# A change to a kernel

A Trainium2 kernel in raw Bass. Each change is traced through the code before it is run; then its result is given, and at the end why.

## The inputs

From the reference program:

~~~python
kernel_name = 'mk_prb_d1_jaxref_r8_c2b5ee'
~~~

The reference program's inputs, by name, type and shape:

~~~text
L0_attn_x: float32 [16, 256, 128]
L0_attn_Wq: float32 [128, 128]
L0_attn_bq: float32 [128]
L0_attn_Wk: float32 [128, 128]
L0_attn_bk: float32 [128]
L0_attn_Wv: float32 [128, 128]
L0_attn_bv: float32 [128]
L0_attn_Wq2: float32 [128, 128]
L0_attn_bq2: float32 [128]
L0_attn_Wk2: float32 [128, 128]
L0_attn_bk2: float32 [128]
L0_attn_Wv2: float32 [128, 128]
L0_attn_bv2: float32 [128]
L0_attn_Wo: float32 [128, 128]
L0_attn_bo: float32 [128]
L0_attn_gamma: float32 [128]
L0_attn_beta: float32 [128]
L0_ffn_wg: float32 [64, 128]
L0_ffn_shared_w1: float32 [768, 128]
L0_ffn_shared_w2: float32 [128, 384]
L0_ffn_expert_w1: float32 [64, 768, 128]
L0_ffn_expert_w2: float32 [64, 128, 384]
~~~

## The kernel

This version passes the check below. Parts that the changes do not touch are left out, as marked.

~~~python
import concourse.bass as bass
from concourse import mybir
from contextlib import ExitStack
def since(count):
    return max(count, 0) if isinstance(count, int) else count
def moments(eng, s, t, mean, var, step, k, eps, done):
    ALU = mybir.AluOpType
    t0, t1, t2 = t[:, 0, :], t[:, 1, :], t[:, 2, :]
    eng.tensor_tensor(t0, s[:, :, 1], s[:, :, 4], ALU.add).then_inc(step, 1)
    eng.tensor_tensor(t1, s[:, :, 1], s[:, :, 4], ALU.subtract).then_inc(step, 1)
    eng.tensor_tensor(t2, s[:, :, 2], s[:, :, 5], ALU.add).then_inc(step, 1)
    eng.wait_ge(step, k + 3)
    eng.tensor_scalar(mean, t0, 0.5, None, ALU.mult).then_inc(step, 1)
    eng.scalar_tensor_tensor(t1, t1, 0.25, t1, ALU.mult, ALU.mult).then_inc(step, 1)
    eng.wait_ge(step, k + 5)
    eng.scalar_tensor_tensor(t2, t2, 1.0 / 128, t1, ALU.mult, ALU.add).then_inc(step, 1)
    eng.wait_ge(step, k + 6)
    eng.tensor_scalar(var, t2, eps, None, ALU.add).then_inc(done, 1)
def block_kernel(nc, x, wqT, wkT, wvT, wq2, wk2, wv2, wo, bq, bk, bv, bq2, bk2, bv2, bo, gamma, beta,
                 wgT, shared_w, expert_w, ident_d, upper_d, before_d, slot_d, cols_d, block4_d, jrow_d,
                 earlier_d, head_d, out):
    fp32, fp16, bf16, i32 = mybir.dt.float32, mybir.dt.float16, mybir.dt.bfloat16, mybir.dt.int32
    ALU, ACT, AX = mybir.AluOpType, mybir.ActivationFunctionType, mybir.AxisListType
    P = 128
    B, L, D = x.shape
    T = B * L
    NT = T // P
    TB = L // P
    E = wgT.shape[1]
    M = 4
    NG = E // M
    CAP, TOPK = 160, 8
    REST = CAP - P
    FC = expert_w.shape[2] // P // 3
    ROW = D + E
    H, DH = 16, D // 16
    NGP = NG + 2
    EPS_LN, EPS_ATT, EPS_QK = 1e-5, 1e-3, 1e-6
    F32_EPS = 1.1920929e-07
    NC_X = 4
    TC = NT // NC_X
    assert NG == B and M * NT == P and P + REST == CAP
    ctx = ExitStack()
    with ctx:
        def sb(name, shape, dt=fp32):
            return ctx.enter_context(nc.sbuf_tensor(name, shape, dt))
        def sem(name):
            return ctx.enter_context(nc.semaphore(name))
        def dram(name, shape, dt=fp32):
            return nc.dram_tensor(name, shape, dt, kind="Internal").ap()
        xng = dram("xng", [T + P, ROW])
        cum_d = dram("cum_d", [E, NT, P], fp16)
        acc = dram("acc", [T + P, D])
        ident = sb("ident", [P, P])
        upper_f, upper = sb("upper_f", [P, P]), sb("upper", [P, P], bf16)
        before_f, before = sb("before_f", [P, P]), sb("before", [P, P], fp16)
        slot_f, slot = sb("slot_f", [P, CAP]), sb("slot", [P, CAP], fp16)
        cols = sb("cols", [P, 8])
        block4 = sb("block4", [P, M])
        jrow = sb("jrow", [P, M + 1])
        earlier, head = sb("earlier", [P, P]), sb("head", [P, P])
        ones, half = sb("ones", [P, P]), sb("half", [P, 8])
# ... lines 63 to 97 left out
        ohr = sb("ohr", [P, M, REST], fp16)
        thr, cnt, tok, hit = (sb(n, [P, M + 1]) for n in ("thr", "cnt", "tok", "hit"))
        le = sb("le", [P, M + 1, P], fp16)
        v_all = sb("v_all", [P, NGP, M + 1])
        idx_all = sb("idx_all", [P, NGP, M + 1], i32)
        idx_g, idx_s = sb("idx_g", [P, M + 1], i32), sb("idx_s", [P, M + 1], i32)
        gath = sb("gath", [P, M + 1, ROW])
        ew = [sb(f"ew{m}", [P, 9 * P]) for m in range(M)]
        xe = sb("xe", [P, M, CAP])
        si, ac = sb("si", [P, 2, FC, CAP]), sb("ac", [P, 2, FC, CAP])
        wr_t, wrest = sb("wr_t", [P, M]), sb("wrest", [P, 1])
        ys = sb("ys", [P, M + 2, D])
        vrep, eq, dup_t = sb("vrep", [P, P]), sb("eq", [P, P]), sb("dup_t", [P, P])
        dup, first, vr = sb("dup", [P, 1]), sb("first", [P, 1]), sb("vr", [P, 1])
        u1, eu, f = (sb(n, [P, TB, 2 * D]) for n in ("u1", "eu", "f"))
        vT = sb("vT", [P, L])
        S_s, qk = sb("S_s", [P, D]), sb("qk", [P, TB, D])
# ... lines 115 to 118 left out
        bank = [ctx.enter_context(nc.psum_tensor(f"bank{i}", [P, 512], fp32)) for i in range(8)]
# ... lines 120 to 134 left out
        gate_c, wt_c, gw_ready, wrest_c = sem("gate_c"), sem("wt_c"), sem("gw_ready"), sem("wrest_c")
        h2_ready = sem("h2_ready")
        waited, waited_sp = sem("waited"), sem("waited_sp")
        gw_out = [sem(f"gw_out{s}") for s in range(2)]
        cump_ready, cum_ready = sem("cump_ready"), sem("cum_ready")
        cum_out = [sem(f"cum_out{s}") for s in range(2)]
        cum_in, tab_zero, cntf_done = sem("cum_in"), sem("tab_zero"), sem("cntf_done")
        base_mm, base_done, jb_done = sem("base_mm"), sem("base_done"), sem("jb_done")
        oh_ready, tab_mm, tab_step, idx_ready = (sem(n) for n in ("oh_ready", "tab_mm", "tab_step", "idx_ready"))
        idxg_c, idxs_c = sem("idxg_copied"), sem("idxs_copied")
        g_in = [sem(f"gathered{m}") for m in range(M + 1)]
        w_in = [sem(f"expert_in{m}") for m in range(M)]
        s_shw = sem("shared_in")
        xeP, xe_done, wrest_done = sem("xe_psum"), sem("xe_done"), sem("wrest_done")
        h_ready, si_ready, ac_ready, y_ready, y_used = (sem(n) for n in
            ("h_ready", "silu_ready", "act_ready", "y_ready", "y_used"))
        ys_ready, s_sc = sem("ys_ready"), [sem(f"scattered{m}") for m in range(M + 1)]
        vrep_ready, vrepT_ready, eq_step, idxs_ready, sum_mm, ysum_ready = (sem(n) for n in
            ("vrep_ready", "vrepT_ready", "eq_step", "idxrest_ready", "sum_mm", "ysum_ready"))
# ... lines 154 to 167 left out
        Y, R, X, A = (bank[3], bank[4]), bank[5], bank[6], bank[7]
        UNITS = M
        NCONST, NATT_IN, NZERO = 9, 17, 7
        ORDER_G = (M, 0, 1, 2, 3)
        def hview(u, which, n):
            return bank[(2 * u + 1 - which) % 3][:, 0:FC * n].rearrange("p (c n) -> p c n", c=FC)
# ... lines 174 to 210 left out
            def store_residual(a):
                sp.wait_ge(res_step, 5 * a + 5)
                sp.sem_inc(waited_sp, 1)
                sp.dma_start(res_st[a, :, :, :], x_sb[:, bass.ds(TB * a, TB), :]).then_inc(res_out, 16)
# ... lines 215 to 228 left out
            def loads(g):
                for m in range(M):
                    sp.wait_ge(y_ready, UNITS * g + 1 + m)
                    sp.sem_inc(waited_sp, 1)
                    sp.dma_start(ew[m][:, :], expert_w[M * g + M + m, :, :]).then_inc(w_in[m], 16)
# ... lines 234 to 237 left out
        def _(pool):
# ... lines 239 to 258 left out
            def attention_rstd(a):
                pool.wait_ge(v2_ready, a + 1)
                pool.tensor_tensor(m2[:, 5, :], m2[:, 4, :], half[:, 0:TB], ALU.pow).then_inc(r2_ready, 1)
# ... lines 262 to 277 left out
                pool.wait_ge(gw_out[s], 16 * B // 2)
            pool.wait_ge(zero_out, 16 * NZERO)
            added_to = (out, acc)
            def gather(g, m):
                pool.wait_ge(idx_ready, g + 1)
                pool.wait_ge(g_in[m], 16 * g)
                pool.sem_inc(waited, 1)
                pool.tensor_copy(idx_g[:, m:m + 1], idx_all[:, g, m:m + 1]).then_inc(idxg_c, 1)
                pool.wait_ge(idxg_c, (M + 1) * g + ORDER_G.index(m) + 1)
                pool.sem_inc(waited, 1)
                pool.indirect_dma_start(out=gath[:, m, :], out_offset=None, in_=xng,
                                        in_offset=bass.IndirectOffsetOnAxis(ap=idx_g[:, m:m + 1], axis=0)
                                        ).then_inc(g_in[m], 16)
            def scatter(g, m):
                prev = {0: 4, 1: 3, 2: 0, 3: 1, 4: 2}[m]
                pool.wait_ge(s_sc[prev], 16 * (g + (1 if prev < m else 0)))
                pool.wait_ge(s_sc[m], 16 * g)
                if m < M:
                    pool.sem_inc(waited, 1)
                    pool.tensor_copy(idx_s[:, m:m + 1], idx_all[:, g, m:m + 1]).then_inc(idxs_c, 1)
                    pool.wait_ge(idxs_c, M * g + m + 1)
                    pool.wait_ge(ys_ready, (M + 1) * g + m + 1)
                    src = ys[:, m, :]
                else:
                    pool.wait_ge(idxs_ready, g + 1)
                    pool.wait_ge(ysum_ready, g + 1)
                    src = ys[:, M + 1, :]
                pool.sem_inc(waited, 1)
                pool.indirect_dma_start(out=added_to[m % 2], out_offset=bass.IndirectOffsetOnAxis(ap=idx_s[:, m:m + 1], axis=0),
                                        in_=src, in_offset=None, compute_op=ALU.add).then_inc(s_sc[m], 16)
            def group(g, last):
                if not last:
                    pool.wait_ge(wrest_done, g + 1)
                    pool.wait_ge(xeP, (M + 1) * g + 2)
                    gather(g + 1, M)
                for m in range(M):
                    scatter(g, m)
                    if not last:
                        gather(g + 1, m)
                scatter(g, M)
            for m in ORDER_G:
                gather(0, m)
            pool.wait_ge(res_out, 16 * B)
            group(0, False)
            with pool.Fori(1, NG - 1) as g:
                group(g, False)
            group(NG - 1, True)
            for m in range(M + 1):
                pool.wait_ge(s_sc[m], 16 * NG)
            pool.dma_start(out[0:T, :].rearrange("(p r) d -> p (r d)", p=P), acc[0:T, :].rearrange("(p r) d -> p (r d)", p=P),
                           max_dma_last_dim=4096, accum_op=ALU.add).then_inc(out_sem, 16)
            pool.wait_ge(out_sem, 16)
        @block.scalar
        def _(act):
# ... lines 332 to 336 left out
            act.dma_start(out[T:T + P, :], zeros[:, 0:D]).then_inc(zero_out, 16)
            act.dma_start(xng[T:T + P, :], zeros[:, 0:ROW]).then_inc(zero_out, 16)
            def shared_silu(a, k):
                act.wait_ge(sh_h2, 2 * a + k + 1)
                act.activation(si[:, k, :, 0:P], hview(k, 1, P), ACT.Silu).then_inc(sh_si, 1)
            def step(b, s, attend):
                a = None if not attend else b - 1 if b is not None else B - 1
# ... lines 344 to 362 left out
                if b is not None:
                    act.wait_ge(cump_ready, b + 1)
                    act.wait_ge(cum_out[s], 16 * ((b - s) // 2 if isinstance(b, int) else ring_i))
                    act.activation(cum[:, s, :, :], RT[0:E, 0:L].rearrange("e (j t) -> e j t", j=TB),
                                   ACT.Copy).then_inc(cum_ready, 1)
                if attend:
                    act.wait_ge(oTp_ready, a + 1)
                    act.wait_ge(z_ready, a)
                    act.activation(oT_s[:, :], A1[:, 0:L], ACT.Copy).then_inc(oT_done, 1)
            step(0, 0, False)
            step(1, 1, True)
# ... lines 374 to 377 left out
            def silu(g, u):
                act.wait_ge(h2_ready, UNITS * g + u + 1)
                act.activation(si[:, u % 2, :, :], hview(u, 1, CAP), ACT.Silu).then_inc(si_ready, 1)
            def xe_copy(g, k):
                act.wait_ge(xeP, (M + 1) * g + max(k, 1) + 1)
                if k == 0:
                    act.wait_ge(h_ready, UNITS * g)
                    act.activation(xe[:, :, P:CAP], X[:, 0:P].rearrange("p (m r) -> p m r", m=M),
                                   ACT.Copy).then_inc(xe_done, 1)
                else:
                    r = 1 if k == 1 else 0
                    act.activation(xe[:, k - 1, 0:P], X[:, r * P:(r + 1) * P], ACT.Copy).then_inc(xe_done, 1)
            def group(g):
                xe_copy(g, 0)
                xe_copy(g, 1)
                silu(g, 0)
                xe_copy(g, 2)
                silu(g, 1)
                xe_copy(g, 3)
                silu(g, 2)
                xe_copy(g, 4)
                silu(g, 3)
            group(0)
            with act.Fori(1, NG) as g:
                group(g)
        @block.vector
        def _(dve):
            dve.memset(ones[:, :], 1.0).then_inc(set_done, 1)
            dve.memset(zeros[:, :], 0.0).then_inc(zdone, 1)
            for c in range(NC_X):
# ... lines 408 to 428 left out
            def shared_act(a, k):
                dve.wait_ge(sh_si, 2 * a + k + 1)
                dve.wait_ge(sh_h, 2 * a + k + 1)
                dve.wait_ge(sh_y, 2 * a)
                dve.tensor_tensor(ac[:, k, :, 0:P], si[:, k, :, 0:P], hview(k, 0, P), ALU.mult).then_inc(sh_ac, 1)
            def finish_scale(a):
                dve.wait_ge(v2_ready, a + 1)
                for j in range(TB):
                    dve.scalar_tensor_tensor(yg[:, j, :], y[:, j, :], m2[:, 3, j:j + 1], gamma_b[:, :], ALU.subtract, ALU.mult).then_inc(res_step, 1)
            def finish_rstd(a):
                dve.wait_ge(res_step, 5 * a + 2)
                dve.wait_ge(r2_ready, a + 1)
                for j in range(TB):
                    dve.tensor_scalar(yg[:, j, :], yg[:, j, :], m2[:, 5, j:j + 1], None, ALU.mult).then_inc(res_step, 1)
            def finish_add(a):
                xg = x_sb[:, bass.ds(TB * a, TB), :]
                dve.wait_ge(res_step, 5 * a + 4)
                dve.wait_ge(y_used, a + 1)
                dve.tensor_tensor(xg, xg, yg[:, :, :], ALU.add).then_inc(res_step, 1)
# ... lines 448 to 548 left out
            dve.wait_ge(base_mm, 1)
            dve.tensor_copy(base[:, :], bank[5][:, 0:NGP]).then_inc(base_done, 1)
            dve.wait_ge(cntf_done, 1)
            dve.tensor_tensor(nxt[:, :], bank[5][:, 0:NGP], cnt_f[:, :], ALU.add).then_inc(base_done, 1)
            dve.wait_ge(base_done, 2)
            for m in range(M):
                dve.tensor_scalar(jb[:, :, m, 1], base[:, :], block4[:, m:m + 1], None, ALU.mult).then_inc(jb_done, 1)
            dve.tensor_copy(jb[:, :, M, 1], base[:, :]).then_inc(jb_done, 1)
            dve.tensor_copy(jb[:, :, :, 0], jrow[:, :].unsqueeze(1).to_broadcast([P, NGP, M + 1])).then_inc(jb_done, 1)
            def table_hot(q):
                dve.wait_ge(tab_mm, q)
                dve.tensor_scalar(ge[:, :], slot[:, :], base[:, bass.ds(q, 1)], None, ALU.is_ge).then_inc(oh_ready, 1)
                dve.wait_ge(oh_ready, 3 * q + 1)
                dve.scalar_tensor_tensor(oh[:, :], slot[:, :], nxt[:, bass.ds(q, 1)], ge[:, :], ALU.is_lt, ALU.mult).then_inc(oh_ready, 1)
                dve.wait_ge(oh_ready, 3 * q + 2)
                dve.tensor_tensor(ohr[:, :, :], oh[:, P:CAP].unsqueeze(1).to_broadcast([P, M, REST]),
                                  block4[:, :].unsqueeze(2).to_broadcast([P, M, REST]), ALU.mult).then_inc(oh_ready, 1)
            def table_tokens(q):
                N = 8
                small = X[:, P:P + 10].rearrange("p (k a) -> p k a", a=2)
                dve.wait_ge(tab_mm, q + 1)
                dve.wait_ge(idx_ready, q)
                dve.tensor_tensor(thr[:, :], cols[:, 0:M + 1], small[:, :, 1], ALU.subtract).then_inc(tab_step, 1)
                dve.wait_ge(tab_step, N * q + 1)
                dve.tensor_tensor(le[:, 0:M, :], A[:, :].rearrange("p (m t) -> p m t", m=M),
                                  thr[:, 0:M].unsqueeze(2).to_broadcast([P, M, P]), ALU.is_le).then_inc(tab_step, 1)
                dve.tensor_scalar(le[:, M, :], X[:, 0:P], thr[:, M:M + 1], None, ALU.is_le).then_inc(tab_step, 1)
                dve.tensor_scalar(hit[:, :], small[:, :, 0], 0.0, None, ALU.is_gt).then_inc(tab_step, 1)
                dve.wait_ge(tab_step, N * q + 4)
                dve.tensor_reduce(cnt[:, :], le[:, :, :], AX.X, ALU.add).then_inc(tab_step, 1)
                dve.wait_ge(tab_step, N * q + 5)
                dve.scalar_tensor_tensor(tok[:, :], small[:, :, 0], float(P), cnt[:, :], ALU.mult, ALU.add).then_inc(tab_step, 1)
                dve.wait_ge(tab_step, N * q + 6)
                dve.scalar_tensor_tensor(tok[:, :], tok[:, :], cols[:, 6:7], hit[:, :], ALU.subtract, ALU.mult).then_inc(tab_step, 1)
                dve.wait_ge(tab_step, N * q + 7)
                dve.tensor_scalar(v_all[:, q, :], tok[:, :], cols[:, 5:6], None, ALU.add).then_inc(tab_step, 1)
                dve.wait_ge(tab_step, N * q + 8)
                dve.tensor_copy(idx_all[:, q, :], v_all[:, q, :]).then_inc(idx_ready, 1)
            def act_mul(g, u):
                dve.wait_ge(si_ready, UNITS * g + u + 1)
                dve.wait_ge(h_ready, UNITS * g + u + 1)
                dve.wait_ge(y_ready, UNITS * g + max(u - 1, 0))
                dve.tensor_tensor(ac[:, u % 2, :, :], si[:, u % 2, :, :], hview(u, 0, CAP), ALU.mult).then_inc(ac_ready, 1)
            def y_copy(g, m):
                dve.wait_ge(y_ready, UNITS * g + 1 + m)
                dve.wait_ge(s_sc[m], 16 * g)
                r = m % 2
                dve.tensor_scalar(ys[:, m, :], Y[r][:, 0:P], gath[:, m, bass.ds(D + M * g + m, 1)],
                                  None, ALU.mult).then_inc(ys_ready, 1)
            def group(g):
                dve.wait_ge(idx_ready, g + 1)
                dve.tensor_scalar(vrep[:, :], ones[:, :], v_all[:, g, M:M + 1], None, ALU.mult).then_inc(vrep_ready, 1)
                dve.wait_ge(g_in[M], 16 * g + 16)
                dve.tensor_tensor(wr_t[:, :], gath[:, M, bass.ds(D + M * g, M)], block4[:, :], ALU.mult).then_inc(wrest_c, 1)
                dve.wait_ge(wrest_c, g + 1)
                dve.tensor_reduce(wrest[:, :], wr_t[:, :], AX.X, ALU.add).then_inc(wrest_done, 1)
                dve.wait_ge(vrepT_ready, g + 1)
                dve.wait_ge(sum_mm, g)
                dve.tensor_scalar(eq[:, :], R[:, 0:P], v_all[:, g, M:M + 1], None, ALU.is_equal).then_inc(eq_step, 1)
                table_hot(g + 2)
                act_mul(g, 0)
                dve.wait_ge(eq_step, 5 * g + 1)
                dve.tensor_tensor(dup_t[:, :], eq[:, :], earlier[:, :], ALU.mult).then_inc(eq_step, 1)
                dve.wait_ge(eq_step, 5 * g + 2)
                dve.tensor_reduce(dup[:, :], dup_t[:, :], AX.X, ALU.add).then_inc(eq_step, 1)
                dve.wait_ge(eq_step, 5 * g + 3)
                dve.tensor_scalar(first[:, :], dup[:, :], 0.5, None, ALU.is_lt).then_inc(eq_step, 1)
                act_mul(g, 1)
                y_copy(g, 0)
                dve.wait_ge(eq_step, 5 * g + 4)
                dve.scalar_tensor_tensor(vr[:, :], v_all[:, g, M:M + 1], cols[:, 5:6], first[:, :], ALU.subtract, ALU.mult).then_inc(eq_step, 1)
                act_mul(g, 2)
                y_copy(g, 1)
                dve.wait_ge(eq_step, 5 * g + 5)
                dve.wait_ge(s_sc[M], 16 * g)
                dve.tensor_scalar(idx_s[:, M:M + 1], vr[:, :], cols[:, 5:6], None, ALU.add).then_inc(idxs_ready, 1)
                act_mul(g, 3)
                y_copy(g, 2)
                table_tokens(g + 2)
                y_copy(g, 3)
                dve.wait_ge(wrest_done, g + 1)
                dve.tensor_scalar(ys[:, M, :], R[:, 0:P], wrest[:, 0:1], None, ALU.mult).then_inc(ys_ready, 1)
                dve.wait_ge(sum_mm, g + 1)
                dve.wait_ge(s_sc[M], 16 * g)
                dve.tensor_copy(ys[:, M + 1, :], R[:, 0:P]).then_inc(ysum_ready, 1)
            for q in range(2):
                table_hot(q)
                dve.wait_ge(jb_done, M + 2)
                table_tokens(q)
            group(0)
            with dve.Fori(1, NG) as g:
                group(g)
        @block.tensor
        def _(pe):
            pe.wait_ge(s_w, 16 * NATT_IN)
# ... lines 644 to 650 left out
            def shared_up(a, k, sa):
                for half_ in (1, 0):
                    pe.wait_ge(sh_ac, 2 * a)
                    pe.wait_ge(sh_si, 2 * a + (k if half_ == 0 else 0))
                    for c in range(FC):
                        w = shw[:, (half_ * FC + c) * P:(half_ * FC + c + 1) * P]
                        last = pe.matmul(hview(k, half_, P)[:, c, :], w, xT[:, sa, k * P:(k + 1) * P], start=True, stop=True)
                    last.then_inc(sh_h2 if half_ else sh_h, 1)
            def shared_down(a, k):
                pe.wait_ge(sh_ac, 2 * a + k + 1)
                pe.wait_ge(y_used, a)
                for c in range(FC):
                    last = pe.matmul(YS[:, k * P:(k + 1) * P], ac[:, k, c, 0:P], shw[:, (2 * FC + c) * P:(2 * FC + c + 1) * P],
                                     start=(c == 0), stop=(c == FC - 1))
                last.then_inc(sh_y, 1)
# ... lines 666 to 725 left out
            pe.wait_ge(cum_in, 16 * 2 * M)
            pe.matmul(bank[5][:, 0:NGP], before[:, :], cumL[:, :, P - 1], start=True, stop=True).then_inc(base_mm, 1)
            def table(q):
                pe.wait_ge(oh_ready, 3 * q + 3)
                pe.matmul(A[:, :], oh[:, 0:P], cumR[:, q, :, :].rearrange("p m t -> p (m t)"), start=True, stop=True)
                pe.matmul(X[:, P:P + 8], oh[:, 0:P], jb[:, q, 0:M, :].rearrange("p m a -> p (m a)"), start=True, stop=True)
                pe.matmul(X[:, 0:P], ohr[:, :, :].rearrange("p m r -> p (m r)"), cumL[:, q, :], start=True, stop=True)
                pe.matmul(X[:, P + 8:P + 10], ohr[:, :, :].rearrange("p m r -> p (m r)"), jb[:, q, M, :], start=True, stop=True).then_inc(tab_mm, 1)
            def up(g, u):
                pe.wait_ge(ac_ready, UNITS * g + max(u - 1, 0))
                pe.wait_ge(xe_done, (M + 1) * g + u + 2)
                pe.wait_ge(w_in[u], 16 * g + 16)
                for half_ in (1, 0):
                    if half_ == 0:
                        pe.wait_ge(si_ready, UNITS * g + u)
                    for c in range(FC):
                        k = half_ * FC + c
                        last = pe.matmul(hview(u, half_, CAP)[:, c, :], ew[u][:, k * P:(k + 1) * P], xe[:, u, :], start=True, stop=True)
                    last.then_inc(h2_ready if half_ else h_ready, 1)
            def down(g, m):
                r = m % 2
                pe.wait_ge(ac_ready, UNITS * g + m + 1)
                pe.wait_ge(ys_ready, (M + 1) * g + max(m - 1, 0))
                for c in range(FC):
                    pe.matmul(Y[r][:, 0:P], ac[:, r, c, 0:P], ew[m][:, (6 + c) * P:(7 + c) * P],
                              start=(c == 0), stop=(c == FC - 1))
                pe.wait_ge(eq_step, 5 * g + 1)
                for c in range(FC):
                    last = pe.matmul(R[32 * m:32 * m + 32, 0:P], ac[:, r, c, P:CAP], ew[m][:, (6 + c) * P:(7 + c) * P],
                                     start=(c == 0), stop=(c == FC - 1))
                last.then_inc(y_ready, 1)
            def rows_T(g, k):
                if k == 1:
                    pe.wait_ge(g_in[M], 16 * g + 16)
                    pe.wait_ge(g_in[0], 16 * g + 16)
                    pe.transpose(X[:, 0:P], gath[:, M, 0:D], ident[:, :])
                    pe.transpose(X[:, P:2 * P], gath[:, 0, 0:D], ident[:, :]).then_inc(xeP, 2)
                else:
                    pe.wait_ge(g_in[k - 1], 16 * g + 16)
                    pe.wait_ge(xe_done, (M + 1) * g + k)
                    pe.transpose(X[:, 0:P], gath[:, k - 1, 0:D], ident[:, :]).then_inc(xeP, 1)
            def group(g):
                pe.wait_ge(idx_ready, g + 2)
                rows_T(g, 1)
                pe.wait_ge(vrep_ready, g + 1)
                pe.wait_ge(ysum_ready, g)
                pe.transpose(R[:, 0:P], vrep[:, :], ident[:, :]).then_inc(vrepT_ready, 1)
                up(g, 0)
                rows_T(g, 2)
                up(g, 1)
                down(g, 0)
                rows_T(g, 3)
                up(g, 2)
                down(g, 1)
                rows_T(g, 4)
                up(g, 3)
                down(g, 2)
                pe.wait_ge(xe_done, (M + 1) * (g + 1))
                table(g + 2)
                down(g, 3)
                pe.wait_ge(ys_ready, (M + 1) * g + M + 1)
                pe.matmul(R[:, 0:P], eq[:, :], ys[:, M, :], start=True, stop=True).then_inc(sum_mm, 1)
            pe.wait_ge(jb_done, M + 2)
            table(0)
            pe.wait_ge(idx_ready, 1)
            table(1)
            group(0)
            with pe.Fori(1, NG) as g:
                group(g)
_VECTORS = ['bq', 'bk', 'bv', 'bq2', 'bk2', 'bv2', 'bo', 'gamma', 'beta']
def kernel(**inputs):
    import numpy as _np
    import concourse.bacc as _bacc
    from concourse import mybir as _mybir
    from concourse.bass_utils import run_bass_kernel_spmd as _run
    a = {n: _np.asarray(v) for n, v in inputs.items()}
    P, M = 128, 4
    x = a['L0_attn_x']
    B, L, D = x.shape
    NT = B * L // P
    def packed(w1, w2):
        up = _np.swapaxes(w1, -1, -2)
        down = _np.swapaxes(w2, -1, -2)
        c = down.shape[-2] // P
        down = down.reshape(down.shape[:-2] + (c, P, D))
        down = _np.swapaxes(down, -3, -2).reshape(down.shape[:-3] + (P, c * D))
        return _np.concatenate([up, down], axis=-1)
    arrays = {'x': x}
    for n in ('Wq', 'Wk', 'Wv'):
        arrays[n + 'T'] = a['L0_attn_' + n].T
    for n in ('Wq2', 'Wk2', 'Wv2', 'Wo'):
        arrays[n] = a['L0_attn_' + n]
    for n in _VECTORS:
        arrays[n] = a['L0_attn_' + n]
    arrays['wgT'] = a['L0_ffn_wg'].T
    arrays['shared_w'] = packed(a['L0_ffn_shared_w1'], a['L0_ffn_shared_w2'])
    arrays['expert_w'] = packed(a['L0_ffn_expert_w1'], a['L0_ffn_expert_w2'])
    p = _np.arange(P)
    row, col = p[:, None], p[None, :]
    rest = P + p % 32
    cols = _np.stack([p, p, p, p, rest, B * L + p, B * L + p + P, -_np.ones(P)], axis=1)
    block4 = (row // 32 == _np.arange(M)[None, :])
    jrow = _np.concatenate([block4 * (row % 32 + 1), row % 32 + 1], axis=1)
    constants = {
        'ident': row == col,
        'upper': row <= col,
        'before': (row // 32 == col // 32) & (row < col),
        'slots': _np.broadcast_to(_np.arange(160)[None, :], (P, 160)),
        'cols': cols,
        'block4': block4,
        'jrow': jrow,
        'earlier': col < row,
        'head': row // 8 == col // 8,
    }
    for n, v in constants.items():
        arrays['c_' + n] = v.astype(_np.float32)
    nc = _bacc.Bacc("TRN2", target_bir_lowering=False, num_devices=1)
    given, args = {}, []
    for n, v in arrays.items():
        v = _np.ascontiguousarray(v)
        given[f"in_{n}"] = v
        args.append(nc.dram_tensor(f"in_{n}", v.shape, _mybir.dt.from_np(v.dtype), kind="ExternalInput").ap())
    args.append(nc.dram_tensor("out_0", (B * L + P, D), _mybir.dt.float32, kind="ExternalOutput").ap())
    block_kernel(nc, *args)
    r = _run(nc, [given], core_ids=[0])
    return r.results[0]["out_0"][:B * L].reshape(B, L, D)
~~~

## The check

Each version is built for the chip and then run in the instruction-level simulator with its race detector on. The run must end, and the outputs must be finite and agree with the reference within bounds. A version can fail by a data race, a semaphore race, a deadlock, NaN or inf, wrong values, a read of memory that it has not written, or a refusal by the build. The simulator fills memory that was never written with NaN and refuses most reads of bytes that still belong to an earlier tile.

## Change 1, to the kernel above

~~~diff
--- before.py
+++ after.py
@@ -98,17 +98,17 @@
         ohr = sb("ohr", [P, M, REST], fp16)
         thr, cnt, tok, hit = (sb(n, [P, M + 1]) for n in ("thr", "cnt", "tok", "hit"))
         le = sb("le", [P, M + 1, P], fp16)
+        nar = sb("nar", [P, P + 2 * (M + 1)])
         v_all = sb("v_all", [P, NGP, M + 1])
-        idx_all = sb("idx_all", [P, NGP, M + 1], i32)
-        idx_g, idx_s = sb("idx_g", [P, M + 1], i32), sb("idx_s", [P, M + 1], i32)
-        gath = sb("gath", [P, M + 1, ROW])
+        idx_g, idx_s = sb("idx_g", [P, 2, M + 1], i32), sb("idx_s", [P, 2, M + 1], i32)
+        gath = sb("gath", [P, 2, M + 1, ROW])
         ew = [sb(f"ew{m}", [P, 9 * P]) for m in range(M)]
-        xe = sb("xe", [P, M, CAP])
+        xe = sb("xe", [P, 2, M, CAP])
         si, ac = sb("si", [P, 2, FC, CAP]), sb("ac", [P, 2, FC, CAP])
-        wr_t, wrest = sb("wr_t", [P, M]), sb("wrest", [P, 1])
+        wr_t, wrest = sb("wr_t", [P, M]), sb("wrest", [P, 2])
         ys = sb("ys", [P, M + 2, D])
-        vrep, eq, dup_t = sb("vrep", [P, P]), sb("eq", [P, P]), sb("dup_t", [P, P])
-        dup, first, vr = sb("dup", [P, 1]), sb("first", [P, 1]), sb("vr", [P, 1])
+        vrep, eq, dup_t = sb("vrep", [P, P]), sb("eq", [P, 2, P]), sb("dup_t", [P, P])
+        dup, first_, vr = sb("dup", [P, 1]), sb("first", [P, 1]), sb("vr", [P, 1])
         u1, eu, f = (sb(n, [P, TB, 2 * D]) for n in ("u1", "eu", "f"))
         vT = sb("vT", [P, L])
         S_s, qk = sb("S_s", [P, D]), sb("qk", [P, TB, D])
@@ -141,7 +141,7 @@
         cum_in, tab_zero, cntf_done = sem("cum_in"), sem("tab_zero"), sem("cntf_done")
         base_mm, base_done, jb_done = sem("base_mm"), sem("base_done"), sem("jb_done")
         oh_ready, tab_mm, tab_step, idx_ready = (sem(n) for n in ("oh_ready", "tab_mm", "tab_step", "idx_ready"))
-        idxg_c, idxs_c = sem("idxg_copied"), sem("idxs_copied")
+        idxs_c, nar_done, rest_done = sem("idxs_copied"), sem("narrow_copied"), sem("rest_scaled")
         g_in = [sem(f"gathered{m}") for m in range(M + 1)]
         w_in = [sem(f"expert_in{m}") for m in range(M)]
         s_shw = sem("shared_in")
@@ -278,50 +278,59 @@
                 pool.wait_ge(gw_out[s], 16 * B // 2)
             pool.wait_ge(zero_out, 16 * NZERO)
             added_to = (out, acc)
-            def gather(g, m):
-                pool.wait_ge(idx_ready, g + 1)
-                pool.wait_ge(g_in[m], 16 * g)
-                pool.sem_inc(waited, 1)
-                pool.tensor_copy(idx_g[:, m:m + 1], idx_all[:, g, m:m + 1]).then_inc(idxg_c, 1)
-                pool.wait_ge(idxg_c, (M + 1) * g + ORDER_G.index(m) + 1)
-                pool.sem_inc(waited, 1)
-                pool.indirect_dma_start(out=gath[:, m, :], out_offset=None, in_=xng,
-                                        in_offset=bass.IndirectOffsetOnAxis(ap=idx_g[:, m:m + 1], axis=0)
+            def gather(g, p, m):
+                pool.indirect_dma_start(out=gath[:, p, m, :], out_offset=None, in_=xng,
+                                        in_offset=bass.IndirectOffsetOnAxis(ap=idx_g[:, p, m:m + 1], axis=0)
                                         ).then_inc(g_in[m], 16)
-            def scatter(g, m):
-                prev = {0: 4, 1: 3, 2: 0, 3: 1, 4: 2}[m]
-                pool.wait_ge(s_sc[prev], 16 * (g + (1 if prev < m else 0)))
-                pool.wait_ge(s_sc[m], 16 * g)
+            def scatter(g, p, m):
+                prev = {0: 3, 1: M, 2: 0, 3: 1, M: 2}[m]
+                pool.wait_ge(s_sc[prev], 16 * (g + (1 if m >= 2 else 0)))
                 if m < M:
-                    pool.sem_inc(waited, 1)
-                    pool.tensor_copy(idx_s[:, m:m + 1], idx_all[:, g, m:m + 1]).then_inc(idxs_c, 1)
-                    pool.wait_ge(idxs_c, M * g + m + 1)
-                    pool.wait_ge(ys_ready, (M + 1) * g + m + 1)
+                    pool.wait_ge(idxs_c, g + 1)
+                    pool.wait_ge(ys_ready, M * g + m + 1)
                     src = ys[:, m, :]
                 else:
                     pool.wait_ge(idxs_ready, g + 1)
                     pool.wait_ge(ysum_ready, g + 1)
                     src = ys[:, M + 1, :]
                 pool.sem_inc(waited, 1)
-                pool.indirect_dma_start(out=added_to[m % 2], out_offset=bass.IndirectOffsetOnAxis(ap=idx_s[:, m:m + 1], axis=0),
+                pool.indirect_dma_start(out=added_to[(p + m) % 2],
+                                        out_offset=bass.IndirectOffsetOnAxis(ap=idx_s[:, p, m:m + 1], axis=0),
                                         in_=src, in_offset=None, compute_op=ALU.add).then_inc(s_sc[m], 16)
-            def group(g, last):
-                if not last:
-                    pool.wait_ge(wrest_done, g + 1)
-                    pool.wait_ge(xeP, (M + 1) * g + 2)
-                    gather(g + 1, M)
-                for m in range(M):
-                    scatter(g, m)
-                    if not last:
-                        gather(g + 1, m)
-                scatter(g, M)
+            def group(g, p, first, last):
+                if not first:
+                    scatter(g - 1, 1 - p, 2)
+                if not last:
+                    pool.wait_ge(idx_ready, g + 2)
+                    if not first:
+                        pool.wait_ge(wrest_done, g)
+                        pool.wait_ge(xeP, (M + 1) * g)
+                    pool.sem_inc(waited, 1)
+                    gather(g + 1, 1 - p, M)
+                    gather(g + 1, 1 - p, 0)
+                if not first:
+                    scatter(g - 1, 1 - p, 3)
+                if not last:
+                    gather(g + 1, 1 - p, 1)
+                if not first:
+                    scatter(g - 1, 1 - p, M)
+                if not last:
+                    gather(g + 1, 1 - p, 2)
+                scatter(g, p, 0)
+                if not last:
+                    gather(g + 1, 1 - p, 3)
+                scatter(g, p, 1)
+            pool.wait_ge(idx_ready, 1)
             for m in ORDER_G:
-                gather(0, m)
+                gather(0, 0, m)
             pool.wait_ge(res_out, 16 * B)
-            group(0, False)
-            with pool.Fori(1, NG - 1) as g:
-                group(g, False)
-            group(NG - 1, True)
+            group(0, 0, True, False)
+            with pool.Fori(0, NG // 2 - 1) as i:
+                group(2 * i + 1, 1, False, False)
+                group(2 * i + 2, 0, False, False)
+            group(NG - 1, 1, False, True)
+            for m in (2, 3, M):
+                scatter(NG - 1, 1, m)
             for m in range(M + 1):
                 pool.wait_ge(s_sc[m], 16 * NG)
             pool.dma_start(out[0:T, :].rearrange("(p r) d -> p (r d)", p=P), acc[0:T, :].rearrange("(p r) d -> p (r d)", p=P),
@@ -378,28 +387,67 @@
             def silu(g, u):
                 act.wait_ge(h2_ready, UNITS * g + u + 1)
                 act.activation(si[:, u % 2, :, :], hview(u, 1, CAP), ACT.Silu).then_inc(si_ready, 1)
-            def xe_copy(g, k):
-                act.wait_ge(xeP, (M + 1) * g + max(k, 1) + 1)
+            def xe_copy(g, p, k):
                 if k == 0:
-                    act.wait_ge(h_ready, UNITS * g)
-                    act.activation(xe[:, :, P:CAP], X[:, 0:P].rearrange("p (m r) -> p m r", m=M),
+                    act.wait_ge(xeP, (M + 1) * g + 2)
+                    act.activation(xe[:, p, :, P:CAP], X[:, 0:P].rearrange("p (m r) -> p m r", m=M),
                                    ACT.Copy).then_inc(xe_done, 1)
                 else:
+                    act.wait_ge(xeP, (M + 1) * g + k + 1)
                     r = 1 if k == 1 else 0
-                    act.activation(xe[:, k - 1, 0:P], X[:, r * P:(r + 1) * P], ACT.Copy).then_inc(xe_done, 1)
-            def group(g):
-                xe_copy(g, 0)
-                xe_copy(g, 1)
+                    act.activation(xe[:, p, k - 1, 0:P], X[:, r * P:(r + 1) * P], ACT.Copy).then_inc(xe_done, 1)
+            def y_copy(g, p, m):
+                act.wait_ge(y_ready, UNITS * g + 1 + m)
+                act.wait_ge(s_sc[m], 16 * g)
+                act.activation(ys[:, m, :], Y[m % 2][:, 0:P], ACT.Copy,
+                               scale=gath[:, p, m, bass.ds(D + M * g + m, 1)]).then_inc(ys_ready, 1)
+            def narrow_copy(q):
+                act.wait_ge(tab_mm, q + 1)
+                act.wait_ge(idx_ready, q)
+                act.activation(nar[:, :], X[:, 0:P + 2 * (M + 1)], ACT.Copy).then_inc(nar_done, 1)
+            def rest_copy(g, p):
+                act.wait_ge(wrest_done, g + 1)
+                act.wait_ge(y_ready, UNITS * (g + 1))
+                act.activation(ys[:, M, :], R[:, 0:P], ACT.Copy, scale=wrest[:, p:p + 1]).then_inc(rest_done, 1)
+            def sum_copy(g):
+                act.wait_ge(sum_mm, g + 1)
+                act.wait_ge(s_sc[M], 16 * g)
+                act.activation(ys[:, M + 1, :], A[:, 0:P], ACT.Copy).then_inc(ysum_ready, 1)
+            def group(g, p, first, last):
+                if not first:
+                    y_copy(g - 1, 1 - p, 2)
                 silu(g, 0)
-                xe_copy(g, 2)
+                xe_copy(g, p, 2)
+                if not first:
+                    y_copy(g - 1, 1 - p, 3)
+                    rest_copy(g - 1, 1 - p)
                 silu(g, 1)
-                xe_copy(g, 3)
+                xe_copy(g, p, 3)
+                if not first:
+                    sum_copy(g - 1)
+                y_copy(g, p, 0)
                 silu(g, 2)
-                xe_copy(g, 4)
+                xe_copy(g, p, 4)
+                y_copy(g, p, 1)
+                if not last:
+                    narrow_copy(g + 2)
                 silu(g, 3)
-            group(0)
-            with act.Fori(1, NG) as g:
-                group(g)
+                if not last:
+                    xe_copy(g + 1, 1 - p, 0)
+                    xe_copy(g + 1, 1 - p, 1)
+            narrow_copy(0)
+            narrow_copy(1)
+            xe_copy(0, 0, 0)
+            xe_copy(0, 0, 1)
+            group(0, 0, True, False)
+            with act.Fori(0, NG // 2 - 1) as i:
+                group(2 * i + 1, 1, False, False)
+                group(2 * i + 2, 0, False, False)
+            group(NG - 1, 1, False, True)
+            y_copy(NG - 1, 1, 2)
+            y_copy(NG - 1, 1, 3)
+            rest_copy(NG - 1, 1)
+            sum_copy(NG - 1)
         @block.vector
         def _(dve):
             dve.memset(ones[:, :], 1.0).then_inc(set_done, 1)
@@ -563,17 +611,17 @@
                 dve.wait_ge(oh_ready, 3 * q + 2)
                 dve.tensor_tensor(ohr[:, :, :], oh[:, P:CAP].unsqueeze(1).to_broadcast([P, M, REST]),
                                   block4[:, :].unsqueeze(2).to_broadcast([P, M, REST]), ALU.mult).then_inc(oh_ready, 1)
-            def table_tokens(q):
-                N = 8
-                small = X[:, P:P + 10].rearrange("p (k a) -> p k a", a=2)
-                dve.wait_ge(tab_mm, q + 1)
-                dve.wait_ge(idx_ready, q)
+            small = nar[:, P:P + 2 * (M + 1)].rearrange("p (k a) -> p k a", a=2)
+            N = 8
+            def table_compare(q):
+                dve.wait_ge(nar_done, q + 1)
                 dve.tensor_tensor(thr[:, :], cols[:, 0:M + 1], small[:, :, 1], ALU.subtract).then_inc(tab_step, 1)
                 dve.wait_ge(tab_step, N * q + 1)
                 dve.tensor_tensor(le[:, 0:M, :], A[:, :].rearrange("p (m t) -> p m t", m=M),
                                   thr[:, 0:M].unsqueeze(2).to_broadcast([P, M, P]), ALU.is_le).then_inc(tab_step, 1)
-                dve.tensor_scalar(le[:, M, :], X[:, 0:P], thr[:, M:M + 1], None, ALU.is_le).then_inc(tab_step, 1)
+                dve.tensor_scalar(le[:, M, :], nar[:, 0:P], thr[:, M:M + 1], None, ALU.is_le).then_inc(tab_step, 1)
                 dve.tensor_scalar(hit[:, :], small[:, :, 0], 0.0, None, ALU.is_gt).then_inc(tab_step, 1)
+            def table_tokens(q, p):
                 dve.wait_ge(tab_step, N * q + 4)
                 dve.tensor_reduce(cnt[:, :], le[:, :, :], AX.X, ALU.add).then_inc(tab_step, 1)
                 dve.wait_ge(tab_step, N * q + 5)
@@ -583,61 +631,60 @@
                 dve.wait_ge(tab_step, N * q + 7)
                 dve.tensor_scalar(v_all[:, q, :], tok[:, :], cols[:, 5:6], None, ALU.add).then_inc(tab_step, 1)
                 dve.wait_ge(tab_step, N * q + 8)
-                dve.tensor_copy(idx_all[:, q, :], v_all[:, q, :]).then_inc(idx_ready, 1)
+                dve.tensor_copy(idx_g[:, p, :], v_all[:, q, :]).then_inc(idx_ready, 1)
             def act_mul(g, u):
                 dve.wait_ge(si_ready, UNITS * g + u + 1)
                 dve.wait_ge(h_ready, UNITS * g + u + 1)
-                dve.wait_ge(y_ready, UNITS * g + max(u - 1, 0))
+                dve.wait_ge(y_ready, since(UNITS * g + u - 1))
                 dve.tensor_tensor(ac[:, u % 2, :, :], si[:, u % 2, :, :], hview(u, 0, CAP), ALU.mult).then_inc(ac_ready, 1)
-            def y_copy(g, m):
-                dve.wait_ge(y_ready, UNITS * g + 1 + m)
-                dve.wait_ge(s_sc[m], 16 * g)
-                r = m % 2
-                dve.tensor_scalar(ys[:, m, :], Y[r][:, 0:P], gath[:, m, bass.ds(D + M * g + m, 1)],
-                                  None, ALU.mult).then_inc(ys_ready, 1)
-            def group(g):
-                dve.wait_ge(idx_ready, g + 1)
-                dve.tensor_scalar(vrep[:, :], ones[:, :], v_all[:, g, M:M + 1], None, ALU.mult).then_inc(vrep_ready, 1)
-                dve.wait_ge(g_in[M], 16 * g + 16)
-                dve.tensor_tensor(wr_t[:, :], gath[:, M, bass.ds(D + M * g, M)], block4[:, :], ALU.mult).then_inc(wrest_c, 1)
+            def group(g, p, first, last):
+                vM = v_all[:, g, M:M + 1]
+                if not first:
+                    act_mul(g - 1, 3)
+                if not last:
+                    table_tokens(g + 1, 1 - p)
+                dve.wait_ge(vrepT_ready, g)
+                dve.tensor_scalar(vrep[:, :], ones[:, :], vM, None, ALU.mult).then_inc(vrep_ready, 1)
+                dve.wait_ge(vrepT_ready, g + 1)
+                dve.wait_ge(sum_mm, since(g - 1))
+                dve.tensor_scalar(eq[:, p, :], A[:, 0:P], vM, None, ALU.is_equal).then_inc(eq_step, 1)
+                act_mul(g, 0)
+                if not first:
+                    dve.wait_ge(s_sc[3], 16 * (g - 1))
+                    dve.wait_ge(s_sc[M], 16 * (g - 1))
+                dve.tensor_copy(idx_s[:, p, 0:M], v_all[:, g, 0:M]).then_inc(idxs_c, 1)
+                dve.tensor_tensor(wr_t[:, :], gath[:, p, M, bass.ds(D + M * g, M)], block4[:, :], ALU.mult).then_inc(wrest_c, 1)
                 dve.wait_ge(wrest_c, g + 1)
-                dve.tensor_reduce(wrest[:, :], wr_t[:, :], AX.X, ALU.add).then_inc(wrest_done, 1)
-                dve.wait_ge(vrepT_ready, g + 1)
-                dve.wait_ge(sum_mm, g)
-                dve.tensor_scalar(eq[:, :], R[:, 0:P], v_all[:, g, M:M + 1], None, ALU.is_equal).then_inc(eq_step, 1)
-                table_hot(g + 2)
-                act_mul(g, 0)
+                dve.wait_ge(rest_done, since(g - 1))
+                dve.tensor_reduce(wrest[:, p:p + 1], wr_t[:, :], AX.X, ALU.add).then_inc(wrest_done, 1)
+                if not last:
+                    table_hot(g + 2)
+                act_mul(g, 1)
                 dve.wait_ge(eq_step, 5 * g + 1)
-                dve.tensor_tensor(dup_t[:, :], eq[:, :], earlier[:, :], ALU.mult).then_inc(eq_step, 1)
+                dve.tensor_tensor(dup_t[:, :], eq[:, p, :], earlier[:, :], ALU.mult).then_inc(eq_step, 1)
                 dve.wait_ge(eq_step, 5 * g + 2)
                 dve.tensor_reduce(dup[:, :], dup_t[:, :], AX.X, ALU.add).then_inc(eq_step, 1)
                 dve.wait_ge(eq_step, 5 * g + 3)
-                dve.tensor_scalar(first[:, :], dup[:, :], 0.5, None, ALU.is_lt).then_inc(eq_step, 1)
-                act_mul(g, 1)
-                y_copy(g, 0)
+                dve.tensor_scalar(first_[:, :], dup[:, :], 0.5, None, ALU.is_lt).then_inc(eq_step, 1)
                 dve.wait_ge(eq_step, 5 * g + 4)
-                dve.scalar_tensor_tensor(vr[:, :], v_all[:, g, M:M + 1], cols[:, 5:6], first[:, :], ALU.subtract, ALU.mult).then_inc(eq_step, 1)
+                dve.scalar_tensor_tensor(vr[:, :], vM, cols[:, 5:6], first_[:, :], ALU.subtract, ALU.mult).then_inc(eq_step, 1)
+                dve.wait_ge(eq_step, 5 * g + 5)
+                dve.tensor_scalar(idx_s[:, p, M:M + 1], vr[:, :], cols[:, 5:6], None, ALU.add).then_inc(idxs_ready, 1)
                 act_mul(g, 2)
-                y_copy(g, 1)
-                dve.wait_ge(eq_step, 5 * g + 5)
-                dve.wait_ge(s_sc[M], 16 * g)
-                dve.tensor_scalar(idx_s[:, M:M + 1], vr[:, :], cols[:, 5:6], None, ALU.add).then_inc(idxs_ready, 1)
-                act_mul(g, 3)
-                y_copy(g, 2)
-                table_tokens(g + 2)
-                y_copy(g, 3)
-                dve.wait_ge(wrest_done, g + 1)
-                dve.tensor_scalar(ys[:, M, :], R[:, 0:P], wrest[:, 0:1], None, ALU.mult).then_inc(ys_ready, 1)
-                dve.wait_ge(sum_mm, g + 1)
-                dve.wait_ge(s_sc[M], 16 * g)
-                dve.tensor_copy(ys[:, M + 1, :], R[:, 0:P]).then_inc(ysum_ready, 1)
-            for q in range(2):
-                table_hot(q)
-                dve.wait_ge(jb_done, M + 2)
-                table_tokens(q)
-            group(0)
-            with dve.Fori(1, NG) as g:
-                group(g)
+                if not last:
+                    table_compare(g + 2)
+            table_hot(0)
+            dve.wait_ge(jb_done, M + 2)
+            table_compare(0)
+            table_tokens(0, 0)
+            table_hot(1)
+            table_compare(1)
+            group(0, 0, True, False)
+            with dve.Fori(0, NG // 2 - 1) as i:
+                group(2 * i + 1, 1, False, False)
+                group(2 * i + 2, 0, False, False)
+            group(NG - 1, 1, False, True)
+            act_mul(NG - 1, 3)
         @block.tensor
         def _(pe):
             pe.wait_ge(s_w, 16 * NATT_IN)
@@ -731,67 +778,84 @@
                 pe.matmul(X[:, P:P + 8], oh[:, 0:P], jb[:, q, 0:M, :].rearrange("p m a -> p (m a)"), start=True, stop=True)
                 pe.matmul(X[:, 0:P], ohr[:, :, :].rearrange("p m r -> p (m r)"), cumL[:, q, :], start=True, stop=True)
                 pe.matmul(X[:, P + 8:P + 10], ohr[:, :, :].rearrange("p m r -> p (m r)"), jb[:, q, M, :], start=True, stop=True).then_inc(tab_mm, 1)
-            def up(g, u):
-                pe.wait_ge(ac_ready, UNITS * g + max(u - 1, 0))
+            def up(g, p, u):
                 pe.wait_ge(xe_done, (M + 1) * g + u + 2)
                 pe.wait_ge(w_in[u], 16 * g + 16)
                 for half_ in (1, 0):
-                    if half_ == 0:
+                    if u > 0 and half_ == 1:
+                        pe.wait_ge(ac_ready, since(UNITS * g + u - 1))
+                    else:
                         pe.wait_ge(si_ready, UNITS * g + u)
+                        if u == 0 and half_ == 0:
+                            pe.wait_ge(ac_ready, UNITS * g)
                     for c in range(FC):
                         k = half_ * FC + c
-                        last = pe.matmul(hview(u, half_, CAP)[:, c, :], ew[u][:, k * P:(k + 1) * P], xe[:, u, :], start=True, stop=True)
+                        last = pe.matmul(hview(u, half_, CAP)[:, c, :], ew[u][:, k * P:(k + 1) * P], xe[:, p, u, :], start=True, stop=True)
                     last.then_inc(h2_ready if half_ else h_ready, 1)
             def down(g, m):
                 r = m % 2
                 pe.wait_ge(ac_ready, UNITS * g + m + 1)
-                pe.wait_ge(ys_ready, (M + 1) * g + max(m - 1, 0))
+                pe.wait_ge(ys_ready, since(M * g + m - 1))
                 for c in range(FC):
                     pe.matmul(Y[r][:, 0:P], ac[:, r, c, 0:P], ew[m][:, (6 + c) * P:(7 + c) * P],
                               start=(c == 0), stop=(c == FC - 1))
-                pe.wait_ge(eq_step, 5 * g + 1)
+                if m == 0:
+                    pe.wait_ge(rest_done, g)
                 for c in range(FC):
                     last = pe.matmul(R[32 * m:32 * m + 32, 0:P], ac[:, r, c, P:CAP], ew[m][:, (6 + c) * P:(7 + c) * P],
                                      start=(c == 0), stop=(c == FC - 1))
                 last.then_inc(y_ready, 1)
-            def rows_T(g, k):
+            def rows_T(g, p, k):
                 if k == 1:
+                    pe.wait_ge(nar_done, g + 2)
                     pe.wait_ge(g_in[M], 16 * g + 16)
+                    pe.transpose(X[:, 0:P], gath[:, p, M, 0:D], ident[:, :])
                     pe.wait_ge(g_in[0], 16 * g + 16)
-                    pe.transpose(X[:, 0:P], gath[:, M, 0:D], ident[:, :])
-                    pe.transpose(X[:, P:2 * P], gath[:, 0, 0:D], ident[:, :]).then_inc(xeP, 2)
+                    pe.transpose(X[:, P:2 * P], gath[:, p, 0, 0:D], ident[:, :]).then_inc(xeP, 2)
                 else:
                     pe.wait_ge(g_in[k - 1], 16 * g + 16)
                     pe.wait_ge(xe_done, (M + 1) * g + k)
-                    pe.transpose(X[:, 0:P], gath[:, k - 1, 0:D], ident[:, :]).then_inc(xeP, 1)
-            def group(g):
-                pe.wait_ge(idx_ready, g + 2)
-                rows_T(g, 1)
+                    pe.transpose(X[:, 0:P], gath[:, p, k - 1, 0:D], ident[:, :]).then_inc(xeP, 1)
+            def rest_sum(g, p):
+                pe.wait_ge(rest_done, g + 1)
+                pe.matmul(A[:, 0:P], eq[:, p, :], ys[:, M, :], start=True, stop=True).then_inc(sum_mm, 1)
+            def group(g, p, first, last):
+                up(g, p, 0)
+                rows_T(g, p, 2)
+                if not first:
+                    down(g - 1, 3)
                 pe.wait_ge(vrep_ready, g + 1)
-                pe.wait_ge(ysum_ready, g)
-                pe.transpose(R[:, 0:P], vrep[:, :], ident[:, :]).then_inc(vrepT_ready, 1)
-                up(g, 0)
-                rows_T(g, 2)
-                up(g, 1)
+                pe.wait_ge(tab_step, 8 * (g + 1) + 2 if not last else 8 * (g + 1))
+                pe.transpose(A[:, 0:P], vrep[:, :], ident[:, :]).then_inc(vrepT_ready, 1)
+                up(g, p, 1)
+                rows_T(g, p, 3)
+                pe.wait_ge(eq_step, 5 * g + 1)
+                if not first:
+                    rest_sum(g - 1, 1 - p)
                 down(g, 0)
-                rows_T(g, 3)
-                up(g, 2)
+                up(g, p, 2)
+                rows_T(g, p, 4)
                 down(g, 1)
-                rows_T(g, 4)
-                up(g, 3)
+                if not last:
+                    pe.wait_ge(ysum_ready, g)
+                    pe.wait_ge(xe_done, (M + 1) * (g + 1))
+                    table(g + 2)
+                up(g, p, 3)
+                if not last:
+                    rows_T(g + 1, 1 - p, 1)
                 down(g, 2)
-                pe.wait_ge(xe_done, (M + 1) * (g + 1))
-                table(g + 2)
-                down(g, 3)
-                pe.wait_ge(ys_ready, (M + 1) * g + M + 1)
-                pe.matmul(R[:, 0:P], eq[:, :], ys[:, M, :], start=True, stop=True).then_inc(sum_mm, 1)
             pe.wait_ge(jb_done, M + 2)
             table(0)
             pe.wait_ge(idx_ready, 1)
             table(1)
-            group(0)
-            with pe.Fori(1, NG) as g:
-                group(g)
+            rows_T(0, 0, 1)
+            group(0, 0, True, False)
+            with pe.Fori(0, NG // 2 - 1) as i:
+                group(2 * i + 1, 1, False, False)
+                group(2 * i + 2, 0, False, False)
+            group(NG - 1, 1, False, True)
+            down(NG - 1, 3)
+            rest_sum(NG - 1, 1)
 _VECTORS = ['bq', 'bk', 'bv', 'bq2', 'bk2', 'bv2', 'bo', 'gamma', 'beta']
 def kernel(**inputs):
     import numpy as _np
~~~

### Trace

1. The diff, in order.
- Buffers: `nar` is new. `idx_g`, `idx_s`, `gath`, `xe` and `eq` gain a parity dimension, `wrest` gains a column, and `idx_all` goes.
- Semaphores: `idxg_c` goes; `nar_done` and `rest_done` are new.
- Pool: gathers lose their own waits and copies. Scatters 2, 3 and M move into the next group, and `added_to` alternates by `(p + m) % 2`.
- Scalar: takes `y_copy`, `narrow_copy`, `rest_copy` and `sum_copy`.
- Vector: `table_tokens` is split and writes `idx_g`. It also writes `idx_s`.
- Tensor: `down(g-1,3)` and `rest_sum` are deferred, `rows_T(g+1,1)` is hoisted, and the vrep transpose and the sum go to bank A (7).
- Loops run `NG // 2 - 1` trips of two groups.

2. Loop cover. Groups are 0, then pairs `2i+1`, `2i+2`, then NG-1. With NG=16, i=0..6 covers 1..14 and the last is 15 with p=1. An even NG fits; the value itself comes from the inputs.

3. Up banks. `hview` gives u=0: 0 (half 1), 1 (half 0); u=1: 2, 0; u=2: 1, 2; u=3: 0, 1.
- `up(g,0)` waits `si_ready` 4g before bank 0 and `ac_ready` 4g before bank 1, which are the readers of u=3.
- `up(g,1)` waits ac 4g for bank 2 and si 4g+1 for bank 0.
- u=2 waits ac 4g+1 and si 4g+2; u=3 waits ac 4g+2 and si 4g+3. Every previous reader is covered.

4. `si` and `ac` reuse. `silu(g,0)` overwrites what `act_mul(g-1,2)` reads. The tensor queue ran `down(g-1,2)` first, which waits `ac_ready` 4g-1, so this is ordered. `act_mul(g,u)` waits `y_ready` 4g+u-1, exactly `down` of two units before.

5. Bank A. Does anything overwrite it early?
- `table(g+2)` waits `ysum_ready` g, and eq(g) was awaited through `eq_step` 5g+1.
- The vrep transpose waits `tab_step` 8(g+1)+2, which is the `le` read. In the last group it waits only 8·NG, while `table_compare(NG)` reads A later than that count. `vrep_ready` NG comes from a vector instruction behind that read on a strict FIFO engine, so this looks closed.
- `rest_sum(NG-1)` waits `rest_done` NG, issued on the scalar queue behind `sum_copy(NG-2)`, which read A.

6. Banks R, X and Y.
- `down(g,0)` waits `rest_done` g before R; `rest_copy` waits `y_ready` 4(g+1). Row bands 32m are separate quadrants, so each `start` clears only its own.
- `rows_T(g+1,1)` waits `nar_done` g+3, which is `narrow_copy(g+2)`. `table` waits `xe_done` 5(g+1).
- Y: `down(g,m)` waits `ys_ready` 4g+m-1, which is `y_copy` two before.

7. Table buffers. `narrow_copy(q)` waits `idx_ready` q, past the last read of `nar` for q-1. `idx_g[1-p]` is rewritten after `act_mul(g-1,3)`, whose `h_ready` follows `rows_T(g-1,4)` and so follows all gathers of g-1. `idx_s[p]` waits `s_sc[3]` and `s_sc[M]` at 16(g-1); their chains cover scatters 0..4 of g-2.

8. Scatter order. Targets for even g are out, acc, out, acc, out, and for odd g the reverse, so they strictly alternate. Each scatter waits for the one two before: m=0 on 3, m=1 on M, then 0, 1, 2. No two accumulates into one tensor overlap.

9. `gath` data. `gather(g+1)` overwrites the slot of g-1. `xeP` 5g covers the transposes, `wrest_done` g the vector read, and each `y_copy(g-1,m)` is covered by an earlier `ys_ready` wait. The vector read of `gath[:, p, M]` lacks a `g_in` wait, but `vrepT_ready` g+1 follows `rows_T(g,1)`, which had it.

10. Deadlock. PE order `up(g,0)`, `rows_T 2`, `down(g-1,3)`, transpose, `up(g,1)` meets ACT's silu 0, xe 2, y 3, rest, silu 1, and DVE's act_mul 3, tokens, vrep, eq, act_mul 0. Pool's `idx_ready` g+2 is met by DVE early in group g. `rows_T(g+1,1)` needs gathers that Pool issues after `scatter(g-1,2)`, available from `y_copy(g-1,2)`. No cycle appears.

11. The semaphores `g_in[m]`. The removed line is `pool.wait_ge(g_in[m], 16 * g)`. Can gather(g+1,m) be issued while gather(g,m) is still counting on the same semaphore?
- m=M and m=0, g≥1: `scatter(g-1, 1-p, 2)` waits `ys_ready` 4(g-1)+3, hence `down(g-1,2)`, which sits after `rows_T(g,1)` with both waits. Ordered.
- m=1: `scatter(g-1,3)` needs `down(g-1,3)`, after `rows_T(g,2)`. Ordered.
- m=2: `scatter(g-1,M)` needs `rest_sum(g-1)`, after `rows_T(g,3)`. Ordered.
- m=3: it is preceded by `scatter(g,0)`, needing only `down(g,0)`. PE runs `down(g,0)`, `up(g,2)`, then `rows_T(g,4)`, the first wait on `g_in[3]` 16g+16. Not ordered after that wait.

12. At g=0 the `scatter(g-1, ...)` calls of step 11 do not exist. Pool issues gathers 0, waits `res_out`, then `idx_ready` 2. That count comes from `table_tokens(1,1)`, which needs `nar_done` 2 and nothing from any gather. So gather(1,M) and gather(1,0) may add to `g_in[M]` and `g_in[0]` while gather(0,M) and gather(0,0) still add theirs. PE's `pe.wait_ge(g_in[M], 16 * g + 16)`, value 16, can then be met by a mixture such as 12+4. m=1 and m=2 are equally open here.

13. Could the shared Pool queue close this? The Trainium skill, "DMA: Bandwidth & Descriptors", says two DMAs in flight on one semaphore let a wait pass before the earlier one has landed, and that same-queue placement does not order completion. It therefore closes nothing. In time, the first gathers likely finish long before, so values would probably be right; the race is one of order.

14. Operands. The scalar engine reads PSUM and takes a `[P,1]` scale, so the moved copies are legal. SBUF grows by a few KiB and the total cannot be formed from the printed lines.

15. Weighing. Data order, banks and progress hold in what is printed. The gather semaphores lost their only guard at g=0, so one wait can be met by increments of two gathers. The forecast is a semaphore race, with doubt only over whether the check treats one Pool queue as ordered.

Verdict before the run: it fails with a semaphore race (chance of passing: 42 in 100).

### Result

The version failed with a semaphore race.

~~~text
SemaphoreRace: Pool (I-440) increments semaphore 165:gathered4 from 16 to 32 and is not ordered after PE (I-2428)'s wait for it >= 16, which can be met by Pool (I-422) (incremented it to 16) and also by this update: on hardware the wait may pass after either.
~~~

## Trying a fix

Step 12 found it: `gathered4` is `g_in[M]`; I-440 is likely gather(1,M), I-422 gather(0,M), and I-2428 the tensor wait at 16 in `rows_T(0, 0, 1)`. Every gather needs its predecessor's full count before issue, so `gather` is the place.

~~~diff
--- before.py
+++ after.py
@@ -280,4 +280,6 @@
             added_to = (out, acc)
             def gather(g, p, m):
+                pool.wait_ge(g_in[m], 16 * g)
+                pool.sem_inc(waited, 1)
                 pool.indirect_dma_start(out=gath[:, p, m, :], out_offset=None, in_=xng,
                                         in_offset=bass.IndirectOffsetOnAxis(ap=idx_g[:, p, m:m + 1], axis=0)
~~~

Each gather's increments now follow the full count of the previous gather on that semaphore, so they follow every increment that a wait at 16g+16 counted. For g=0 the wait is for zero. The awaited DMA is already issued and needs nothing further, so no deadlock arises; `waited` grows by 80 and stays below its former total in the printed lines. The remaining risk is a hidden second fault, chiefly bank A in the last group, where step 5 leans on queue order. Chance of passing: 80 in 100.

The patched version passed the check.

The run confirms that the message is gone and that no second fault stops the check. The patched version was not run on a chip.

The patch cures the fault and restores the removed wait, together with one of the two removed counts on `waited`. It gives up issuing `gather(g+1, m)` while `gather(g, m)` is in flight. "Every gather needs its predecessor's full count" is too strong: order after PE's wait also serves, and by step 11 the gathers issued in groups from g=1 on had it through the scatters, all but m=3.

## Why change 1 failed

An increment that a wait did not count is safe when it is ordered after that wait, or after the increments which the wait counted. This is the settled rule for waits on at least a count. The message states the first way; the passing patch uses the second.

Before the change both ways held. `pool.wait_ge(g_in[m], 16 * g)` gave the second. The waits on `xeP` and `wrest_done`, and the scatter ahead of each later gather, gave the first.

A chip can be harmed (not run). The Trainium skill, "DMA: Bandwidth & Descriptors", says that engine completions of two DMAs in flight on one semaphore can fill the count before the first has landed. PE could then transpose rows of `gath` that have not landed.

The trace in hindsight. The forecast was right, and step 12 decided it with the very semaphore of the message. Step 11's last case, m=3, is real in the code at g=0 but unreported; the patched version closes it with the same wait in `gather`.

Step 15 is false in "lost their only guard at g=0". The earlier kernel also had `pool.wait_ge(wrest_done, g + 1)` and `pool.wait_ge(xeP, (M + 1) * g + 2)`, which at g=0 ask for 1 and 2, and for m = 1, 2 and 3 the scatter before each gather. Either guard would have been enough.

Step 5 closed the last-group read of bank A with "looks closed", resting on strict FIFO order. The patched version passed with those lines as they were, so the check accepts that order; the run does not prove the reason given. The failure settles step 15's doubt: here one Pool queue alone does not order the increments of the two gathers.

To carry over. When gathers into alternating buffers keep one semaphore per stream, check for each gather, above all in the peeled first group, that its issue is ordered after the previous gather's full count or after the consumer's wait for that count; a second buffer protects the data slot, not the semaphore.
